# Prologue rebalanced across engines: mixing-weight split, weight low parts, load order and first y halves

A Trainium2 kernel in raw Bass, reviewed for correctness before it was run.

## The reference

~~~python
import numpy as np
import jax
import jax.numpy as jnp
def _softmax(x, axis=-1):
    return jax.nn.softmax(x, axis=axis)
def _gelu(x):
    return jax.nn.gelu(x, approximate=True)
def _silu(x):
    return jax.nn.silu(x)
def _sigmoid(x):
    return jax.nn.sigmoid(x)
def _layernorm(x, axis=-1, eps=1e-05):
    m = jnp.mean(x, axis=axis, keepdims=True)
    v = jnp.var(x, axis=axis, keepdims=True)
    return (x - m) / jnp.sqrt(v + eps)
def _scatter_add(tgt, idx, src, axis=0):
    return tgt.at[idx].add(src)
def _segment_sum(src, seg, n):
    return jax.ops.segment_sum(src, seg, n)
kernel_name = 'mk_adaln_ffn_d1_seqx_r4_35b4e8'
def setup_inputs(seed: int=0):
    np.random.seed(seed)
    _w = jnp.asarray
    def _rec_inputs():
        import jax
        import jax.numpy as jnp
        _rk = jax.random.key(seed)
        x = -0.000125 + 0.9999 * jax.random.normal(jax.random.fold_in(_rk, 1), (128, 64, 1024), jnp.float32)
        _lenS = 64 - jax.random.randint(jax.random.fold_in(_rk, 7), (128,), 0, max(1, 64 // 4) + 1, jnp.int32)
        _lenS2 = 64 - jax.random.randint(jax.random.fold_in(_rk, 8), (128,), 0, max(1, 64 // 4) + 1, jnp.int32)
        cond_128 = 0.0061147 + 1.02565 * jax.random.normal(jax.random.fold_in(_rk, 11), (128, 128), jnp.float32)
        return (x, cond_128)
    x, cond_128 = _rec_inputs()
    def _L0_cond_setup():
        import jax, jax.numpy as jnp
        import numpy as np
        K = 8
        T = 1.0
        D_EMBD = 128
        IN_C = 64
        OUT_C = 64
        BS = 32
        H = 1024
        HID = 128
        key = jax.random.key(seed)
        ks = jax.random.split(key, 10)
        s = lambda fan_in: 1.0 / np.sqrt(fan_in)
        return {'x': jax.random.normal(ks[0], (BS, IN_C, H), dtype=jnp.float32), 'embedding': jax.random.normal(ks[1], (BS, D_EMBD), dtype=jnp.float32), 'W0': jax.random.normal(ks[2], (D_EMBD, HID), dtype=jnp.float32) * s(D_EMBD), 'b0': jnp.zeros((HID,), dtype=jnp.float32), 'W1': jax.random.normal(ks[3], (HID, HID), dtype=jnp.float32) * s(HID), 'b1': jnp.zeros((HID,), dtype=jnp.float32), 'W2': jax.random.normal(ks[4], (HID, K), dtype=jnp.float32) * s(HID), 'b2': jnp.zeros((K,), dtype=jnp.float32), 'weight': jax.random.normal(ks[5], (K, OUT_C, IN_C, 1), dtype=jnp.float32) * s(IN_C), 'bias_k': jax.random.normal(ks[6], (K, OUT_C), dtype=jnp.float32) * 0.1}
    _L0_cond_all = _L0_cond_setup()
    _L0_cond_in = {k: v for k, v in _L0_cond_all.items() if k in ('W0', 'b0', 'W1', 'b1', 'W2', 'b2', 'weight', 'bias_k')}
    del _L0_cond_all
    def _L0_ffn_setup():
        import jax, jax.numpy as jnp
        import numpy as np
        R = 16
        NUM_EXPERTS = 8
        TOP_K = 2
        LORA_ALPHA = 32
        SCALING = LORA_ALPHA / R
        key = jax.random.key(seed)
        ks = jax.random.split(key, 6)
        d_in, d_out = (1024, 1024)
        x = jax.random.normal(ks[0], (4, 512, d_in), dtype=jnp.float32)
        W_base = jax.random.normal(ks[1], (d_out, d_in), dtype=jnp.float32) * 0.02
        b_base = jax.random.normal(ks[2], (d_out,), dtype=jnp.float32) * 0.02
        W_router = jax.random.normal(ks[3], (NUM_EXPERTS, d_in), dtype=jnp.float32) * 0.01
        A = jax.random.normal(ks[4], (NUM_EXPERTS, R, d_in), dtype=jnp.float32) * 0.02
        B = jax.random.normal(ks[5], (NUM_EXPERTS, d_out, R), dtype=jnp.float32) * 0.02
        return {'x': x, 'W_base': W_base, 'b_base': b_base, 'W_router': W_router, 'A': A, 'B': B}
    _L0_ffn_all = _L0_ffn_setup()
    _L0_ffn_in = {k: v for k, v in _L0_ffn_all.items() if k in ('W_base', 'b_base', 'W_router', 'A', 'B')}
    del _L0_ffn_all
    return {'x': x, 'cond_128': cond_128, 'L0_cond_W0': _L0_cond_in['W0'], 'L0_cond_b0': _L0_cond_in['b0'], 'L0_cond_W1': _L0_cond_in['W1'], 'L0_cond_b1': _L0_cond_in['b1'], 'L0_cond_W2': _L0_cond_in['W2'], 'L0_cond_b2': _L0_cond_in['b2'], 'L0_cond_weight': _L0_cond_in['weight'], 'L0_cond_bias_k': _L0_cond_in['bias_k'], 'L0_ffn_W_base': _L0_ffn_in['W_base'], 'L0_ffn_b_base': _L0_ffn_in['b_base'], 'L0_ffn_W_router': _L0_ffn_in['W_router'], 'L0_ffn_A': _L0_ffn_in['A'], 'L0_ffn_B': _L0_ffn_in['B']}
def reference(x, cond_128, L0_cond_W0, L0_cond_b0, L0_cond_W1, L0_cond_b1, L0_cond_W2, L0_cond_b2, L0_cond_weight, L0_cond_bias_k, L0_ffn_W_base, L0_ffn_b_base, L0_ffn_W_router, L0_ffn_A, L0_ffn_B):
    import jax
    import jax.numpy as jnp
    def _L0_cond_ref(x, embedding, W0, b0, W1, b1, W2, b2, weight, bias_k):
        import jax, jax.numpy as jnp
        import numpy as np
        K = 8
        T = 1.0
        D_EMBD = 128
        IN_C = 64
        OUT_C = 64
        BS = 32
        H = 1024
        HID = 128
        h = jax.nn.gelu(embedding @ W0 + b0, approximate=False)
        h = jax.nn.gelu(h @ W1 + b1, approximate=False)
        att = jax.nn.softmax((h @ W2 + b2) / T, axis=-1)
        agg_w = jnp.einsum('bk,koi->boi', att, weight[..., 0])
        agg_b = att @ bias_k
        out = jnp.einsum('boi,bih->boh', agg_w, x) + agg_b[:, :, None]
        return out
    def _L0_ffn_ref(x, W_base, b_base, W_router, A, B):
        import jax, jax.numpy as jnp
        import numpy as np
        R = 16
        NUM_EXPERTS = 8
        TOP_K = 2
        LORA_ALPHA = 32
        SCALING = LORA_ALPHA / R
        orig_shape = x.shape
        d_in = x.shape[-1]
        x_flat = x.reshape(-1, d_in)
        logits = x_flat @ W_router.T
        probs = jax.nn.softmax(logits, axis=-1)
        topk_probs, topk_idx = jax.lax.top_k(probs, TOP_K)
        topk_probs = topk_probs / jnp.sum(topk_probs, axis=-1, keepdims=True)
        onehot = jax.nn.one_hot(topk_idx, NUM_EXPERTS, dtype=x.dtype)
        combine = jnp.einsum('nk,nke->ne', topk_probs, onehot)
        h = jnp.einsum('nd,erd->ner', x_flat, A)
        hw = h * combine[:, :, None]
        expert_out = jnp.einsum('ner,eor->no', hw, B) * SCALING
        base_out = x_flat @ W_base.T + b_base
        out = base_out + expert_out
        return out.reshape(*orig_shape[:-1], W_base.shape[0])
    x = x + _L0_ffn_ref(_L0_cond_ref(x, cond_128, L0_cond_W0, L0_cond_b0, L0_cond_W1, L0_cond_b1, L0_cond_W2, L0_cond_b2, L0_cond_weight, L0_cond_bias_k), L0_ffn_W_base, L0_ffn_b_base, L0_ffn_W_router, L0_ffn_A, L0_ffn_B)
    return x
_drawn_inputs = setup_inputs
def setup_inputs(seed=0):
    import zlib
    import numpy as np
    out = dict(_drawn_inputs(seed))
    spreads = {'L0_cond_b0': (0.0, 0.778), 'L0_cond_b1': (0.0, 0.466), 'L0_cond_b2': (0.0, 0.446)}
    factors = {'L0_ffn_b_base': 2.874}
    for name, (base, spread) in spreads.items():
        noise = np.random.default_rng([zlib.crc32(name.encode()), seed]).standard_normal(out[name].shape)
        drawn = base * np.exp(spread * noise) if base else spread * noise
        out[name] = jnp.asarray(drawn.astype(out[name].dtype))
    for name, factor in factors.items():
        out[name] = (out[name] * factor).astype(out[name].dtype)
    return out
~~~

## The kernel before

This version passed the check below.

~~~python
from contextlib import ExitStack
import numpy as np
import concourse.bass as bass
from concourse import mybir
ALU = mybir.AluOpType
ACT = mybir.ActivationFunctionType
F32 = mybir.dt.float32
F32R = mybir.dt.float32r
U32 = mybir.dt.uint32
AX_X = mybir.AxisListType.X
P = 128
BATCH, CH, D = 128, 64, 1024
HID = 128
KERNELS = 8
EXPERTS, RANK = 8, 16
ER = EXPERTS * RANK
PAIR = P // CH
TILES = BATCH // PAIR
DC = D // P
BANK = 512
AR = ER + EXPERTS
WIDE = AR + D
CUTS = (0, 384, 772, WIDE)
SLOTS = 4
STAGE = 4
STAGE_CHUNKS = 4
LORA_SCALE = 2.0
HALVES = 2
HC = DC // HALVES
HD = D // HALVES
SMALL = {}
_at = 0
for _name, _width in (("condT", BATCH), ("w0", HID), ("b0", 1), ("w1", HID), ("b1", 1), ("w2", KERNELS),
                      ("b2", KERNELS), ("ident", P), ("expert_no", 2 * EXPERTS)):
    SMALL[_name] = slice(_at, _at + _width)
    _at += _width
SMALL_COLS = _at
MIX_COLS = CH + CH * CH
MIX_ROWS, ATT_LO = 40, slice(32, 40)
def out_columns(piece):
    first = max(CUTS[piece], AR)
    return slice(first - AR, CUTS[piece + 1] - AR), slice(first - CUTS[piece], CUTS[piece + 1] - CUTS[piece])
def build(nc, x, small, mix_w, wide, b_base, bT, out):
    x_tiles = x.rearrange("(t p) h -> t p h", p=P)
    out_tiles = out.rearrange("(t p) h -> t p h", p=P)
    agg_w_dram = nc.dram_tensor("agg_w_rows", (BATCH * CH, CH), F32, kind="Internal").ap()
    agg_b_dram = nc.dram_tensor("agg_b_rows", (BATCH * CH,), F32, kind="Internal").ap()
    agg_w_pairs = agg_w_dram.rearrange("(t p) o -> t p o", p=P)
    agg_b_pairs = agg_b_dram.rearrange("(t n) -> t n", n=P)
    with ExitStack() as ctx:
        def sb(name, shape, dt=F32):
            return ctx.enter_context(nc.sbuf_tensor(name, shape, dt))
        def sem(name):
            return ctx.enter_context(nc.semaphore(name))
        w_hi = sb("w_hi", [P, DC, WIDE], F32R)
        w_lo = sb("w_lo", [P, DC, WIDE], F32R)
        b_hi = sb("b_hi", [P, D], F32R)
        b_lo = sb("b_lo", [P, D], F32R)
        bias_out = sb("bias_out", [P, D])
        x_sb = sb("x_sb", [P, SLOTS, D])
        x_hi = sb("x_hi", [P, 2, D], F32R)
        x_lo = sb("x_lo", [P, 2, D], F32R)
        mix = sb("mix", [P, SLOTS, P])
        mix_parts = sb("mix_parts", [P, 2, 2 * P], F32R)
        bias_y = sb("bias_y", [P, SLOTS, P])
        y_sb = sb("y_sb", [P, D])
        y_parts = sb("y_parts", [P, 2 * 2 * D + CH], F32R)
        y_hi = y_parts[:, 0:2 * D].rearrange("p (u n) -> p u n", u=2)
        y_lo = y_parts[:, 2 * D:4 * D].rearrange("p (u n) -> p u n", u=2)
        mix_w_parts = y_parts[0:MIX_ROWS, 0:MIX_COLS]
        logits_sb = sb("logits_sb", [P, EXPERTS])
        top_val = sb("top_val", [P, 8])
        top_gap = sb("top_gap", [P, 1])
        top_idx = sb("top_idx", [P, 8], U32)
        picked = sb("picked", [P, 2, EXPERTS])
        ratio = sb("ratio", [P, 1])
        scaled_sum = sb("scaled_sum", [P, 1])
        first_w = sb("first_w", [P, 1])
        expert_w = sb("expert_w", [P, EXPERTS])
        hw = sb("hw", [P, ER])
        hwT_hi = sb("hwT_hi", [P, P], F32R)
        hwT_lo = sb("hwT_lo", [P, P], F32R)
        small_sb = sb("small_sb", [P, SMALL_COLS])
        w_stage = sb("w_stage", [P, STAGE, STAGE_CHUNKS * (CUTS[3] - CUTS[2])])
        h1T = sb("h1T", [P, BATCH])
        h2T = sb("h2T", [P, BATCH])
        score = sb("score", [P, KERNELS])
        neg_max = sb("neg_max", [P, 1])
        score_exp = sb("score_exp", [P, KERNELS])
        exp_sum = sb("exp_sum", [P, 1])
        exp_inv = sb("exp_inv", [P, 1])
        att = sb("att", [P, MIX_ROWS])
        attT = sb("attT", [MIX_ROWS, BATCH], F32R)
        mix_space = sb("mix_space", [BATCH, MIX_COLS])
        mix_w_raw = mix_space[0:MIX_ROWS, :]
        agg_w = mix_space[:, 0:CH * CH]
        agg_b = sb("agg_b", [BATCH, CH])
        ident = small_sb[:, SMALL["ident"]]
        expert_no = small_sb[:, SMALL["expert_no"]].rearrange("p (s e) -> p s e", s=2)
        ps_main = ctx.enter_context(nc.psum_tensor("ps_main", [P, 2, 3, BANK], F32))
        ps_y = ctx.enter_context(nc.psum_tensor("ps_y", [P, HC, 2, P], F32))
        ps_y_flat = ps_y[:].rearrange("p c k n -> p (c k n)")
        small_in = sem("small_in")
        mix_w_in = sem("mix_w_in")
        w_in = [sem(f"w_in{s}") for s in range(STAGE)]
        bias_out_in = sem("bias_out_in")
        cond_mm = sem("cond_mm")
        gelu_done = sem("gelu_done")
        att_step = sem("att_step")
        score_exped = sem("score_exped")
        mix_w_hi_done = sem("mix_w_hi_done")
        mix_w_lo_done = sem("mix_w_lo_done")
        attT_hi_done = sem("attT_hi_done")
        attT_lo_done = sem("attT_lo_done")
        agg_b_mm = sem("agg_b_mm")
        agg_b_done = sem("agg_b_done")
        agg_mm = sem("agg_mm")
        agg_done = [sem("agg_done_dve"), sem("agg_done_act")]
        agg_b_out = sem("agg_b_out")
        agg_w_out = sem("agg_w_out")
        mix_zeroed = sem("mix_zeroed")
        w_hi_done = sem("w_hi_done")
        w_lo_done = [sem("w_lo_done_dve"), sem("w_lo_done_pool")]
        x_in = [sem(f"x_in{s}") for s in range(SLOTS)]
        mix_in = [sem(f"mix_in{s}") for s in range(SLOTS)]
        bias_y_in = [sem(f"bias_y_in{s}") for s in range(SLOTS)]
        stored = [sem(f"stored{s}") for s in range(SLOTS)]
        x_hi_done = sem("x_hi_done")
        x_lo_done = sem("x_lo_done")
        x_biased = sem("x_biased")
        mix_hi_done = sem("mix_hi_done")
        mix_lo_done = sem("mix_lo_done")
        y_mm = sem("y_mm")
        y_part = sem("y_part")
        y_summed = sem("y_summed")
        y_hi_done = sem("y_hi_done")
        y_lo_done = sem("y_lo_done")
        ar_mm = sem("ar_mm")
        routed = sem("routed")
        ratio_done = sem("ratio_done")
        hw_done = sem("hw_done")
        hwT_mm = sem("hwT_mm")
        hwT_hi_done = sem("hwT_hi_done")
        hwT_lo_done = sem("hwT_lo_done")
        out_mm = sem("out_mm")
        out_done = sem("out_done")
        ROUTE_STEPS = 8
        AGG_BANKS = CH * CH // BANK
        QUARTER = MIX_COLS // 4
        wide_chunks = wide.rearrange("(c p) n -> p c n", p=P)
        weights, stages = [], []
        for k in range(3):
            piece, width = slice(CUTS[k], CUTS[k + 1]), CUTS[k + 1] - CUTS[k]
            for c in range(0, DC, STAGE_CHUNKS):
                part = (slice(None), slice(c, c + STAGE_CHUNKS), piece)
                stages.append(w_stage[:, len(weights) % STAGE, 0:STAGE_CHUNKS * width].rearrange(
                    "p (c n) -> p c n", c=STAGE_CHUNKS))
                weights.append((wide_chunks[part], w_hi[part], w_lo[part]))
        stages.append(w_stage[:, len(weights) % STAGE, 0:D])
        weights.append((bT, b_hi[:], b_lo[:]))
        LOW_BY = [0, 1, 0, 1, 0, 1, 0]
        def staged(n):
            return stages[n]
        def wait_split(eng, n):
            eng.wait_ge(w_lo_done[LOW_BY[n]], LOW_BY[:n + 1].count(LOW_BY[n]))
        def over_tiles(eng, tile):
            with eng.Fori(0, TILES // SLOTS - 1) as turn:
                for s in range(SLOTS):
                    tile(turn * SLOTS + s, s, SLOTS, turn)
            for s in range(SLOTS):
                tile(TILES - SLOTS + s, s, SLOTS - 1 - s, TILES // SLOTS - 1)
        def moved(turn, dmas=1):
            return turn * (16 * dmas) + 16 * dmas
        def halves(t, g):
            return t * HALVES + g + 1
        block = ctx.enter_context(nc.Block())
        @block.sync
        def _(sp):
            def load_mix(s, rows):
                for par in range(PAIR):
                    blk = slice(par * CH, (par + 1) * CH)
                    sp.dma_start(mix[blk, s, blk], rows[blk, :]).then_inc(mix_in[s], 16)
            def load_bias_y(s, t):
                sp.dma_start(bias_y[:, s, :], agg_b_pairs[t].partition_broadcast(P)).then_inc(bias_y_in[s], 16)
            def load_x(t):
                sp.dma_start(x_sb[:, t, :], x_tiles[t]).then_inc(x_in[t], 16)
            def load_weight(n):
                if n >= STAGE:
                    wait_split(sp, n - STAGE)
                sp.dma_start(staged(n), weights[n][0]).then_inc(w_in[n % STAGE], 16)
            sp.dma_start(small_sb[:], small).then_inc(small_in, 16)
            sp.dma_start(mix_w_raw, mix_w).then_inc(mix_w_in, 16)
            load_x(0)
            load_weight(0)
            load_weight(1)
            load_x(1)
            load_weight(2)
            load_weight(3)
            sp.dma_start(bias_out[:], b_base.partition_broadcast(P)).then_inc(bias_out_in, 16)
            sp.wait_ge(agg_b_done, 1)
            sp.dma_start(agg_b_dram.rearrange("(b o) -> b o", b=BATCH), agg_b[:]).then_inc(agg_b_out, 16)
            sp.wait_ge(agg_b_out, 16)
            for t in range(2):
                load_bias_y(t, t)
            sp.wait_ge(mix_zeroed, 1)
            for n in range(2):
                sp.wait_ge(agg_done[n], AGG_BANKS // 2)
            for t in range(2):
                for par in range(PAIR):
                    b, blk = t * PAIR + par, slice(par * CH, (par + 1) * CH)
                    sp.dma_start(mix[blk, t, blk], agg_w[b:b + 1, :].rearrange("b (i o) -> b i o", i=CH)
                                 ).then_inc(mix_in[t], 16)
            load_weight(4)
            load_weight(5)
            load_weight(6)
            sp.dma_start(agg_w_dram.rearrange("(b i) o -> b (i o)", b=BATCH), agg_w).then_inc(agg_w_out, 16)
            for t in range(2, SLOTS):
                load_bias_y(t, t)
                load_x(t)
            sp.wait_ge(agg_w_out, 16)
            for t in range(2, SLOTS):
                load_mix(t, agg_w_pairs[t])
            def tile(t, s, ahead, turn):
                sp.wait_ge(out_done, t + 1)
                sp.dma_start(out_tiles[t], x_sb[:, s, :]).then_inc(stored[s], 16)
                if ahead >= SLOTS:
                    load_mix(s, agg_w_pairs[t + SLOTS])
                    load_bias_y(s, t + SLOTS)
                    sp.wait_ge(stored[s], moved(turn))
                    sp.dma_start(x_sb[:, s, :], x_tiles[t + SLOTS]).then_inc(x_in[s], 16)
            over_tiles(sp, tile)
            for s in range(SLOTS):
                sp.wait_ge(stored[s], 16 * (TILES // SLOTS))
        @block.tensor
        def _(pe):
            def y_products(u, g):
                for j in range(HC):
                    cols = slice((g * HC + j) * P, (g * HC + j + 1) * P)
                    dst = ps_y[:, j, :, :].rearrange("p k n -> p (k n)")
                    nc.tensor.matmul(dst, x_hi[:, u, cols], mix_parts[:, u, :], start=True, stop=False)
                    mm = nc.tensor.matmul(dst, x_lo[:, u, cols], mix_parts[:, u, :], start=False, stop=True)
                mm.then_inc(y_mm, 1)
            def piece_products(u, k, c):
                cols, piece = slice(c * P, (c + 1) * P), slice(CUTS[k], CUTS[k + 1])
                dst = ps_main[:, u, k, 0:CUTS[k + 1] - CUTS[k]]
                nc.tensor.matmul(dst, y_hi[:, u, cols], w_hi[:, c, piece], start=c == 0, stop=False)
                nc.tensor.matmul(dst, y_hi[:, u, cols], w_lo[:, c, piece], start=False, stop=False)
                return nc.tensor.matmul(dst, y_lo[:, u, cols], w_hi[:, c, piece], start=False, stop=c == DC - 1)
            def expert_products(u, stat, mov):
                for k in range(3):
                    res, at = out_columns(k)
                    mm = nc.tensor.matmul(ps_main[:, u, k, at], stat[:], mov[:, res], start=False, stop=True,
                                          skip_group_check=True)
                return mm
            def chain(dst, stat, mov, done):
                nc.tensor.matmul(dst, stat, mov, start=True, stop=True).then_inc(done, 1)
            pe.wait_ge(small_in, 16)
            chain(ps_y_flat[:, 0:BATCH], small_sb[:, SMALL["w0"]], small_sb[:, SMALL["condT"]], cond_mm)
            pe.wait_ge(gelu_done, 1)
            chain(ps_y_flat[:, BANK:BANK + BATCH], small_sb[:, SMALL["w1"]], h1T[:], cond_mm)
            pe.wait_ge(gelu_done, 2)
            chain(ps_y_flat[:, 0:KERNELS], h2T[:], small_sb[:, SMALL["w2"]], cond_mm)
            pe.wait_ge(att_step, 4)
            chain(ps_y_flat[0:MIX_ROWS, BANK:BANK + BATCH], att[:], ident, cond_mm)
            pe.wait_ge(attT_lo_done, 1)
            pe.wait_ge(mix_w_lo_done, 1)
            chain(ps_y_flat[:, 0:CH], attT[:], mix_w_parts[:, 0:CH], agg_b_mm)
            for g in range(AGG_BANKS):
                cols = slice(CH + g * BANK, CH + (g + 1) * BANK)
                pe.wait_ge(mix_w_lo_done, -(-cols.stop // QUARTER))
                if g >= 6:
                    pe.wait_ge(agg_done[g % 2], (g - 6) // 2 + 1)
                chain(ps_main[:, g // 3 % 2, g % 3, :], attT[:], mix_w_parts[:, cols], agg_mm)
            pe.wait_ge(agg_b_done, 1)
            pe.wait_ge(x_lo_done, 1)
            pe.wait_ge(mix_lo_done, 1)
            y_products(0, 0)
            pe.wait_ge(y_summed, 1)
            y_products(0, 1)
            def tile(t, s, ahead, turn):
                u = s % 2
                if ahead >= 1:
                    pe.wait_ge(x_lo_done, t + 2)
                    pe.wait_ge(mix_lo_done, t + 2)
                    pe.wait_ge(y_summed, halves(t, 1))
                    y_products(1 - u, 0)
                for c in range(DC):
                    if c % HC == 0:
                        pe.wait_ge(y_lo_done, halves(t, c // HC))
                        wait_split(pe, c // HC)
                    mm = piece_products(u, 0, c)
                mm.then_inc(ar_mm, 1)
                if ahead >= 1:
                    pe.wait_ge(y_summed, halves(t + 1, 0))
                    y_products(1 - u, 1)
                for n in range(2, 6):
                    wait_split(pe, n)
                for c in range(DC):
                    piece_products(u, 1, c)
                for c in range(DC):
                    if c == DC - 2:
                        pe.wait_ge(hw_done, t + 1)
                        nc.tensor.transpose(ps_main[:, 1 - u, 0, 0:P], hw[:], ident).then_inc(hwT_mm, 1)
                    piece_products(u, 2, c)
                wait_split(pe, 6)
                pe.wait_ge(hwT_hi_done, t + 1)
                expert_products(u, hwT_hi, b_hi)
                expert_products(u, hwT_hi, b_lo)
                pe.wait_ge(hwT_lo_done, t + 1)
                expert_products(u, hwT_lo, b_hi).then_inc(out_mm, 1)
            over_tiles(pe, tile)
        @block.scalar
        def _(act):
            def split_weight(n):
                act.wait_ge(w_in[n % STAGE], 16 * (n // STAGE + 1))
                nc.scalar.copy(weights[n][1], staged(n)).then_inc(w_hi_done, 1)
            def x_high(s):
                nc.scalar.copy(x_hi[:, s % 2, :], x_sb[:, s, :]).then_inc(x_hi_done, 1)
            def mix_high(s):
                nc.scalar.copy(mix_parts[:, s % 2, 0:P], mix[:, s, :]).then_inc(mix_hi_done, 1)
            def y_high(u, g):
                half = slice(g * HD, (g + 1) * HD)
                nc.scalar.copy(y_hi[:, u, half], y_sb[:, half]).then_inc(y_hi_done, 1)
            act.wait_ge(cond_mm, 1)
            nc.scalar.activation(h1T[:], ps_y_flat[:, 0:BATCH], ACT.Gelu,
                                 bias=small_sb[:, SMALL["b0"]]).then_inc(gelu_done, 1)
            act.wait_ge(cond_mm, 2)
            nc.scalar.activation(h2T[:], ps_y_flat[:, BANK:BANK + BATCH], ACT.Gelu,
                                 bias=small_sb[:, SMALL["b1"]]).then_inc(gelu_done, 1)
            act.wait_ge(att_step, 2)
            nc.scalar.activation(score_exp[:], score[:], ACT.Exp, bias=neg_max[:, 0:1],
                                 accum_out=exp_sum[:, 0:1]).then_inc(score_exped, 1)
            act.wait_ge(cond_mm, 4)
            nc.scalar.copy(attT[:], ps_y_flat[0:MIX_ROWS, BANK:BANK + BATCH]).then_inc(attT_hi_done, 1)
            act.wait_ge(x_in[0], 16)
            x_high(0)
            split_weight(0)
            for g in range(1, AGG_BANKS, 2):
                act.wait_ge(agg_mm, g + 1)
                nc.scalar.copy(agg_w[:, g * BANK:(g + 1) * BANK],
                               ps_main[:, g // 3 % 2, g % 3, :]).then_inc(agg_done[1], 1)
            act.wait_ge(x_in[1], 16)
            x_high(1)
            split_weight(1)
            act.wait_ge(mix_in[0], 16 * PAIR)
            mix_high(0)
            act.wait_ge(mix_in[1], 16 * PAIR)
            mix_high(1)
            split_weight(2)
            act.wait_ge(y_summed, 1)
            y_high(0, 0)
            act.wait_ge(y_summed, 2)
            y_high(0, 1)
            for n in range(3, len(weights)):
                split_weight(n)
            def tile(t, s, ahead, turn):
                if ahead >= 1:
                    act.wait_ge(y_summed, halves(t + 1, 0))
                    y_high((s + 1) % 2, 0)
                act.wait_ge(routed, t * ROUTE_STEPS + 3)
                nc.scalar.activation(ratio[:], top_gap[:], ACT.Exp).then_inc(ratio_done, 1)
                if ahead >= 2:
                    n, its_turn = (s + 2) % SLOTS, turn + (s + 2) // SLOTS
                    act.wait_ge(y_mm, halves(t, 1))
                    act.wait_ge(mix_in[n], moved(its_turn, PAIR))
                    mix_high(n)
                    act.wait_ge(x_in[n], moved(its_turn))
                    x_high(n)
                if ahead >= 1:
                    act.wait_ge(y_summed, halves(t + 1, 1))
                    y_high((s + 1) % 2, 1)
                act.wait_ge(hwT_mm, t + 1)
                nc.scalar.copy(hwT_hi[:], ps_main[:, 1 - s % 2, 0, 0:P]).then_inc(hwT_hi_done, 1)
            over_tiles(act, tile)
        @block.gpsimd
        def _(pool):
            nc.gpsimd.memset(mix[:], 0.0).then_inc(mix_zeroed, 1)
            def mix_low(s):
                u = s % 2
                nc.gpsimd.tensor_tensor(mix_parts[:, u, P:2 * P], mix[:, s, :], mix_parts[:, u, 0:P].bitcast(F32),
                                        ALU.subtract).then_inc(mix_lo_done, 1)
            def add_bias(s):
                nc.gpsimd.tensor_tensor(x_sb[:, s, :], x_sb[:, s, :], bias_out[:], ALU.add).then_inc(x_biased, 1)
            def split_weight(n):
                pool.wait_ge(w_hi_done, n + 1)
                nc.gpsimd.tensor_tensor(weights[n][2], staged(n), weights[n][1].bitcast(F32),
                                        ALU.subtract).then_inc(w_lo_done[1], 1)
            split_weight(1)
            pool.wait_ge(mix_hi_done, 1)
            mix_low(0)
            pool.wait_ge(mix_hi_done, 2)
            mix_low(1)
            pool.wait_ge(bias_out_in, 16)
            pool.wait_ge(x_lo_done, 1)
            add_bias(0)
            for n in range(3, len(weights), 2):
                split_weight(n)
            def tile(t, s, ahead, turn):
                if ahead >= 1:
                    pool.wait_ge(x_lo_done, t + 2)
                    add_bias((s + 1) % SLOTS)
                if ahead >= 2:
                    pool.wait_ge(mix_hi_done, t + 3)
                    mix_low((s + 2) % SLOTS)
            over_tiles(pool, tile)
        @block.vector
        def _(dve):
            def split_weight(n):
                dve.wait_ge(w_hi_done, n + 1)
                nc.vector.tensor_tensor(weights[n][2], staged(n), weights[n][1].bitcast(F32),
                                        ALU.subtract).then_inc(w_lo_done[0], 1)
            def x_low(s):
                u = s % 2
                nc.vector.tensor_tensor(x_lo[:, u, :], x_sb[:, s, :], x_hi[:, u, :].bitcast(F32),
                                        ALU.subtract).then_inc(x_lo_done, 1)
            def y_sum(t, s, g):
                half = y_sb[:, g * HD:(g + 1) * HD].rearrange("p (c n) -> p c n", c=HC)
                dve.wait_ge(y_mm, halves(t, g))
                nc.vector.tensor_tensor(half, ps_y[:, :, 0, :],
                                        bias_y[:, s, :].unsqueeze(1).to_broadcast([P, HC, P]),
                                        ALU.add).then_inc(y_part, 1)
                dve.wait_ge(y_part, halves(t, g))
                nc.vector.tensor_tensor(half, ps_y[:, :, 1, :], half, ALU.add).then_inc(y_summed, 1)
            def y_low(t, u, g):
                half = slice(g * HD, (g + 1) * HD)
                dve.wait_ge(y_hi_done, halves(t, g))
                nc.vector.tensor_tensor(y_lo[:, u, half], y_sb[:, half], y_hi[:, u, half].bitcast(F32),
                                        ALU.subtract).then_inc(y_lo_done, 1)
            def mix_w_split(q):
                cols, low = slice(q * QUARTER, (q + 1) * QUARTER), slice(0, KERNELS)
                nc.vector.tensor_copy(mix_w_parts[:, cols], mix_w_raw[:, cols]).then_inc(mix_w_hi_done, 1)
                dve.wait_ge(mix_w_hi_done, q + 1)
                nc.vector.tensor_tensor(mix_w_parts[low, cols], mix_w_raw[low, cols],
                                        mix_w_parts[low, cols].bitcast(F32), ALU.subtract).then_inc(mix_w_lo_done, 1)
            dve.wait_ge(mix_w_in, 16)
            mix_w_split(0)
            mix_w_split(1)
            dve.wait_ge(cond_mm, 3)
            nc.vector.tensor_tensor(score[:], ps_y_flat[:, 0:KERNELS], small_sb[:, SMALL["b2"]],
                                    ALU.add).then_inc(att_step, 1)
            dve.wait_ge(att_step, 1)
            nc.vector.tensor_reduce(neg_max[:], score[:], AX_X, ALU.max, negate=True).then_inc(att_step, 1)
            dve.wait_ge(score_exped, 1)
            nc.vector.reciprocal(exp_inv[:], exp_sum[:]).then_inc(att_step, 1)
            dve.wait_ge(att_step, 3)
            blocks = MIX_ROWS // KERNELS
            nc.vector.tensor_scalar(att[:].rearrange("p (r k) -> p r k", r=blocks),
                                    score_exp[:].unsqueeze(1).to_broadcast([P, blocks, KERNELS]),
                                    exp_inv[:, 0:1], None, ALU.mult).then_inc(att_step, 1)
            dve.wait_ge(attT_hi_done, 1)
            nc.vector.tensor_tensor(attT[ATT_LO, :], ps_y_flat[ATT_LO, BANK:BANK + BATCH],
                                    attT[ATT_LO, :].bitcast(F32), ALU.subtract).then_inc(attT_lo_done, 1)
            mix_w_split(2)
            mix_w_split(3)
            dve.wait_ge(agg_b_mm, 1)
            nc.vector.tensor_copy(agg_b[:], ps_y_flat[:, 0:CH]).then_inc(agg_b_done, 1)
            for g in range(0, AGG_BANKS, 2):
                dve.wait_ge(agg_mm, g + 1)
                nc.vector.tensor_copy(agg_w[:, g * BANK:(g + 1) * BANK],
                                      ps_main[:, g // 3 % 2, g % 3, :]).then_inc(agg_done[0], 1)
            dve.wait_ge(x_hi_done, 1)
            x_low(0)
            split_weight(0)
            dve.wait_ge(x_hi_done, 2)
            x_low(1)
            dve.wait_ge(bias_y_in[0], 16)
            for g in range(HALVES):
                y_sum(0, 0, g)
                y_low(0, 0, g)
            for n in range(2, len(weights), 2):
                split_weight(n)
            def tile(t, s, ahead, turn):
                u = s % 2
                after = (s + 1) % SLOTS
                if ahead >= 1:
                    dve.wait_ge(bias_y_in[after], moved(turn + (s + 1) // SLOTS))
                    y_sum(t + 1, after, 0)
                    y_low(t + 1, 1 - u, 0)
                step = t * ROUTE_STEPS
                logits = ps_main[:, u, 0, ER:AR]
                dve.wait_ge(ar_mm, t + 1)
                nc.vector.tensor_copy(logits_sb[:], logits).then_inc(routed, 1)
                nc.vector.max(top_val[:], logits).then_inc(routed, 1)
                dve.wait_ge(routed, step + 2)
                nc.vector.tensor_tensor(top_gap[:], top_val[:, 1:2], top_val[:, 0:1],
                                        ALU.subtract).then_inc(routed, 1)
                nc.vector.max_index(top_idx[:], top_val[:], logits_sb[:]).then_inc(routed, 1)
                dve.wait_ge(routed, step + 4)
                nc.vector.tensor_tensor(picked[:], expert_no,
                                        top_idx[:, 0:2].unsqueeze(2).to_broadcast([P, 2, EXPERTS]),
                                        ALU.is_equal).then_inc(routed, 1)
                dve.wait_ge(ratio_done, t + 1)
                nc.vector.tensor_scalar(scaled_sum[:], ratio[:], 1.0 / LORA_SCALE, 1.0 / LORA_SCALE,
                                        ALU.mult, ALU.add).then_inc(routed, 1)
                dve.wait_ge(routed, step + 5)
                nc.vector.scalar_tensor_tensor(expert_w[:], picked[:, 1, :], ratio[:, 0:1], picked[:, 0, :],
                                               ALU.mult, ALU.add).then_inc(routed, 1)
                dve.wait_ge(routed, step + 6)
                nc.vector.reciprocal(first_w[:], scaled_sum[:]).then_inc(routed, 1)
                dve.wait_ge(routed, step + 8)
                nc.vector.scalar_tensor_tensor(
                    hw[:].rearrange("p (e r) -> p e r", e=EXPERTS),
                    ps_main[:, u, 0, 0:ER].rearrange("p (e r) -> p e r", e=EXPERTS), first_w[:, 0:1],
                    expert_w[:].unsqueeze(2).to_broadcast([P, EXPERTS, RANK]), ALU.mult, ALU.mult).then_inc(hw_done, 1)
                if ahead >= 1:
                    y_sum(t + 1, after, 1)
                    y_low(t + 1, 1 - u, 1)
                if ahead >= 2:
                    dve.wait_ge(x_hi_done, t + 3)
                    x_low((s + 2) % SLOTS)
                dve.wait_ge(hwT_hi_done, t + 1)
                nc.vector.tensor_tensor(hwT_lo[:], ps_main[:, 1 - u, 0, 0:P], hwT_hi[:].bitcast(F32),
                                        ALU.subtract).then_inc(hwT_lo_done, 1)
                res, at = out_columns(0)
                dve.wait_ge(x_biased, t + 1)
                dve.wait_ge(out_mm, t + 1)
                nc.vector.tensor_tensor(x_sb[:, s, res], ps_main[:, u, 0, at], x_sb[:, s, res], ALU.add)
                rest = x_sb[:, s, res.stop:D].rearrange("p (k n) -> p k n", k=2)
                nc.vector.tensor_tensor(rest, ps_main[:, u, 1:3, out_columns(1)[1]], rest,
                                        ALU.add).then_inc(out_done, 1)
            over_tiles(dve, tile)
def kernel(x, cond_128, L0_cond_W0, L0_cond_b0, L0_cond_W1, L0_cond_b1, L0_cond_W2, L0_cond_b2,
           L0_cond_weight, L0_cond_bias_k, L0_ffn_W_base, L0_ffn_b_base, L0_ffn_W_router, L0_ffn_A, L0_ffn_B):
    import concourse.bacc as bacc
    from concourse.bass_utils import run_bass_kernel_spmd
    def lay(a):
        return np.ascontiguousarray(a)
    x = np.asarray(x)
    small = np.zeros((P, SMALL_COLS), x.dtype)
    small[:, SMALL["condT"]] = np.asarray(cond_128).T
    small[:, SMALL["w0"]] = L0_cond_W0
    small[:, SMALL["b0"]] = np.asarray(L0_cond_b0).reshape(HID, 1)
    small[:, SMALL["w1"]] = L0_cond_W1
    small[:, SMALL["b1"]] = np.asarray(L0_cond_b1).reshape(HID, 1)
    small[:, SMALL["w2"]] = L0_cond_W2
    small[:, SMALL["b2"]] = np.asarray(L0_cond_b2).reshape(1, KERNELS)
    small[:, SMALL["ident"]] = np.eye(P)
    small[:, SMALL["expert_no"]] = np.tile(np.arange(EXPERTS), 2)
    wide = np.concatenate([np.asarray(L0_ffn_A).reshape(ER, D), np.asarray(L0_ffn_W_router),
                           np.asarray(L0_ffn_W_base)], axis=0)
    mix_rows = np.concatenate([L0_cond_bias_k, np.asarray(L0_cond_weight)[..., 0].transpose(0, 2, 1)
                               .reshape(KERNELS, CH * CH)], axis=1)
    mix_w = np.zeros((MIX_ROWS, MIX_COLS), mix_rows.dtype)
    for first in (0, KERNELS, ATT_LO.start):
        mix_w[first:first + KERNELS] = mix_rows
    arrays = {
        "x": lay(x.reshape(BATCH * CH, D)),
        "small": small,
        "mix_w": mix_w,
        "wide": lay(wide.T),
        "b_base": lay(L0_ffn_b_base),
        "bT": lay(np.asarray(L0_ffn_B).transpose(0, 2, 1).reshape(ER, D)),
    }
    nc = bacc.Bacc("TRN2", target_bir_lowering=False, num_devices=1)
    ins = [nc.dram_tensor("in_" + name, a.shape, mybir.dt.from_np(a.dtype), kind="ExternalInput").ap()
           for name, a in arrays.items()]
    out = nc.dram_tensor("result", (BATCH * CH, D), F32, kind="ExternalOutput").ap()
    build(nc, *ins, out)
    run = run_bass_kernel_spmd(nc, [{"in_" + name: a for name, a in arrays.items()}], core_ids=[0])
    return run.results[0]["result"].reshape(x.shape)
~~~

## The change

The change shortens the work before the tile loop. The split of the mixing weights into high and low parts is shared: VectorE takes two quarters, ScalarE and GpSimd take the other two, and the low parts of the wide weights move mostly to GpSimd. The second half of tile 0's y product goes to two idle `ps_main` banks, so that TensorE need not wait for the first half to be summed. Weight loads 5 and 6 are issued after the x loads, and VectorE makes the first two low parts of `mix`.

~~~diff
--- before.py
+++ after.py
@@ -99,18 +99,19 @@
         expert_no = small_sb[:, SMALL["expert_no"]].rearrange("p (s e) -> p s e", s=2)
         ps_main = ctx.enter_context(nc.psum_tensor("ps_main", [P, 2, 3, BANK], F32))
         ps_y = ctx.enter_context(nc.psum_tensor("ps_y", [P, HC, 2, P], F32))
         ps_y_flat = ps_y[:].rearrange("p c k n -> p (c k n)")
+        ps_y_first = ps_main[:, 1, 1:3, :].rearrange("p h (c k n) -> p (h c) k n", k=2, n=P)
         small_in = sem("small_in")
         mix_w_in = sem("mix_w_in")
         w_in = [sem(f"w_in{s}") for s in range(STAGE)]
         bias_out_in = sem("bias_out_in")
         cond_mm = sem("cond_mm")
         gelu_done = sem("gelu_done")
         att_step = sem("att_step")
         score_exped = sem("score_exped")
-        mix_w_hi_done = sem("mix_w_hi_done")
-        mix_w_lo_done = sem("mix_w_lo_done")
+        mix_w_hi_done = [sem("mix_w_hi_done_dve"), sem("mix_w_hi_done_act")]
+        mix_w_lo_done = [sem("mix_w_lo_done_dve"), sem("mix_w_lo_done_pool")]
         attT_hi_done = sem("attT_hi_done")
         attT_lo_done = sem("attT_lo_done")
         agg_b_mm = sem("agg_b_mm")
         agg_b_done = sem("agg_b_done")
@@ -157,9 +158,9 @@
                     "p (c n) -> p c n", c=STAGE_CHUNKS))
                 weights.append((wide_chunks[part], w_hi[part], w_lo[part]))
         stages.append(w_stage[:, len(weights) % STAGE, 0:D])
         weights.append((bT, b_hi[:], b_lo[:]))
-        LOW_BY = [0, 1, 0, 1, 0, 1, 0]
+        LOW_BY = [0, 1, 1, 0, 1, 1, 1]
         def staged(n):
             return stages[n]
         def wait_split(eng, n):
             eng.wait_ge(w_lo_done[LOW_BY[n]], LOW_BY[:n + 1].count(LOW_BY[n]))
@@ -168,8 +169,14 @@
                 for s in range(SLOTS):
                     tile(turn * SLOTS + s, s, SLOTS, turn)
             for s in range(SLOTS):
                 tile(TILES - SLOTS + s, s, SLOTS - 1 - s, TILES // SLOTS - 1)
+        def mix_quarter(q):
+            return slice(q * QUARTER, (q + 1) * QUARTER), q // 2, q % 2 + 1
+        def mix_low_parts(engine, q):
+            cols, low = mix_quarter(q)[0], slice(0, KERNELS)
+            return engine.tensor_tensor(mix_w_parts[low, cols], mix_w_raw[low, cols],
+                                        mix_w_parts[low, cols].bitcast(F32), ALU.subtract)
         def moved(turn, dmas=1):
             return turn * (16 * dmas) + 16 * dmas
         def halves(t, g):
             return t * HALVES + g + 1
@@ -210,14 +217,14 @@
                     b, blk = t * PAIR + par, slice(par * CH, (par + 1) * CH)
                     sp.dma_start(mix[blk, t, blk], agg_w[b:b + 1, :].rearrange("b (i o) -> b i o", i=CH)
                                  ).then_inc(mix_in[t], 16)
             load_weight(4)
-            load_weight(5)
-            load_weight(6)
             sp.dma_start(agg_w_dram.rearrange("(b i) o -> b (i o)", b=BATCH), agg_w).then_inc(agg_w_out, 16)
             for t in range(2, SLOTS):
                 load_bias_y(t, t)
                 load_x(t)
+            load_weight(5)
+            load_weight(6)
             sp.wait_ge(agg_w_out, 16)
             for t in range(2, SLOTS):
                 load_mix(t, agg_w_pairs[t])
             def tile(t, s, ahead, turn):
@@ -232,12 +239,12 @@
             for s in range(SLOTS):
                 sp.wait_ge(stored[s], 16 * (TILES // SLOTS))
         @block.tensor
         def _(pe):
-            def y_products(u, g):
+            def y_products(u, g, into=ps_y):
                 for j in range(HC):
                     cols = slice((g * HC + j) * P, (g * HC + j + 1) * P)
-                    dst = ps_y[:, j, :, :].rearrange("p k n -> p (k n)")
+                    dst = into[:, j, :, :].rearrange("p k n -> p (k n)")
                     nc.tensor.matmul(dst, x_hi[:, u, cols], mix_parts[:, u, :], start=True, stop=False)
                     mm = nc.tensor.matmul(dst, x_lo[:, u, cols], mix_parts[:, u, :], start=False, stop=True)
                 mm.then_inc(y_mm, 1)
             def piece_products(u, k, c):
@@ -262,22 +269,24 @@
             chain(ps_y_flat[:, 0:KERNELS], h2T[:], small_sb[:, SMALL["w2"]], cond_mm)
             pe.wait_ge(att_step, 4)
             chain(ps_y_flat[0:MIX_ROWS, BANK:BANK + BATCH], att[:], ident, cond_mm)
             pe.wait_ge(attT_lo_done, 1)
-            pe.wait_ge(mix_w_lo_done, 1)
+            pe.wait_ge(mix_w_lo_done[0], 1)
             chain(ps_y_flat[:, 0:CH], attT[:], mix_w_parts[:, 0:CH], agg_b_mm)
             for g in range(AGG_BANKS):
                 cols = slice(CH + g * BANK, CH + (g + 1) * BANK)
-                pe.wait_ge(mix_w_lo_done, -(-cols.stop // QUARTER))
+                _, maker, count = mix_quarter(-(-cols.stop // QUARTER) - 1)
+                pe.wait_ge(mix_w_lo_done[maker], count)
                 if g >= 6:
                     pe.wait_ge(agg_done[g % 2], (g - 6) // 2 + 1)
                 chain(ps_main[:, g // 3 % 2, g % 3, :], attT[:], mix_w_parts[:, cols], agg_mm)
             pe.wait_ge(agg_b_done, 1)
             pe.wait_ge(x_lo_done, 1)
             pe.wait_ge(mix_lo_done, 1)
             y_products(0, 0)
-            pe.wait_ge(y_summed, 1)
-            y_products(0, 1)
+            for n in range(2):
+                pe.wait_ge(agg_done[n], AGG_BANKS // 2)
+            y_products(0, 1, into=ps_y_first)
             def tile(t, s, ahead, turn):
                 u = s % 2
                 if ahead >= 1:
                     pe.wait_ge(x_lo_done, t + 2)
@@ -320,38 +329,41 @@
                 nc.scalar.copy(mix_parts[:, s % 2, 0:P], mix[:, s, :]).then_inc(mix_hi_done, 1)
             def y_high(u, g):
                 half = slice(g * HD, (g + 1) * HD)
                 nc.scalar.copy(y_hi[:, u, half], y_sb[:, half]).then_inc(y_hi_done, 1)
+            def mix_w_high(q):
+                cols = mix_quarter(q)[0]
+                nc.scalar.copy(mix_w_parts[:, cols], mix_w_raw[:, cols]).then_inc(mix_w_hi_done[1], 1)
             act.wait_ge(cond_mm, 1)
             nc.scalar.activation(h1T[:], ps_y_flat[:, 0:BATCH], ACT.Gelu,
                                  bias=small_sb[:, SMALL["b0"]]).then_inc(gelu_done, 1)
             act.wait_ge(cond_mm, 2)
             nc.scalar.activation(h2T[:], ps_y_flat[:, BANK:BANK + BATCH], ACT.Gelu,
                                  bias=small_sb[:, SMALL["b1"]]).then_inc(gelu_done, 1)
+            act.wait_ge(mix_w_in, 16)
+            mix_w_high(2)
             act.wait_ge(att_step, 2)
             nc.scalar.activation(score_exp[:], score[:], ACT.Exp, bias=neg_max[:, 0:1],
                                  accum_out=exp_sum[:, 0:1]).then_inc(score_exped, 1)
+            mix_w_high(3)
             act.wait_ge(cond_mm, 4)
             nc.scalar.copy(attT[:], ps_y_flat[0:MIX_ROWS, BANK:BANK + BATCH]).then_inc(attT_hi_done, 1)
             act.wait_ge(x_in[0], 16)
             x_high(0)
-            split_weight(0)
             for g in range(1, AGG_BANKS, 2):
                 act.wait_ge(agg_mm, g + 1)
                 nc.scalar.copy(agg_w[:, g * BANK:(g + 1) * BANK],
                                ps_main[:, g // 3 % 2, g % 3, :]).then_inc(agg_done[1], 1)
+            split_weight(0)
             act.wait_ge(x_in[1], 16)
             x_high(1)
-            split_weight(1)
-            act.wait_ge(mix_in[0], 16 * PAIR)
-            mix_high(0)
-            act.wait_ge(mix_in[1], 16 * PAIR)
-            mix_high(1)
-            split_weight(2)
-            act.wait_ge(y_summed, 1)
-            y_high(0, 0)
-            act.wait_ge(y_summed, 2)
-            y_high(0, 1)
+            for s in range(2):
+                act.wait_ge(mix_in[s], 16 * PAIR)
+                mix_high(s)
+                split_weight(1 + s)
+            for g in range(HALVES):
+                act.wait_ge(y_summed, g + 1)
+                y_high(0, g)
             for n in range(3, len(weights)):
                 split_weight(n)
             def tile(t, s, ahead, turn):
                 if ahead >= 1:
@@ -384,18 +396,20 @@
             def split_weight(n):
                 pool.wait_ge(w_hi_done, n + 1)
                 nc.gpsimd.tensor_tensor(weights[n][2], staged(n), weights[n][1].bitcast(F32),
                                         ALU.subtract).then_inc(w_lo_done[1], 1)
-            split_weight(1)
-            pool.wait_ge(mix_hi_done, 1)
-            mix_low(0)
-            pool.wait_ge(mix_hi_done, 2)
-            mix_low(1)
+            pool.wait_ge(mix_zeroed, 1)
+            for q in range(2, 4):
+                _, maker, count = mix_quarter(q)
+                pool.wait_ge(mix_w_hi_done[maker], count)
+                mix_low_parts(nc.gpsimd, q).then_inc(mix_w_lo_done[maker], 1)
+            pool.wait_ge(mix_w_lo_done[1], 2)
+            for n in range(len(weights)):
+                if LOW_BY[n] == 1:
+                    split_weight(n)
             pool.wait_ge(bias_out_in, 16)
             pool.wait_ge(x_lo_done, 1)
             add_bias(0)
-            for n in range(3, len(weights), 2):
-                split_weight(n)
             def tile(t, s, ahead, turn):
                 if ahead >= 1:
                     pool.wait_ge(x_lo_done, t + 2)
                     add_bias((s + 1) % SLOTS)
@@ -412,64 +426,71 @@
             def x_low(s):
                 u = s % 2
                 nc.vector.tensor_tensor(x_lo[:, u, :], x_sb[:, s, :], x_hi[:, u, :].bitcast(F32),
                                         ALU.subtract).then_inc(x_lo_done, 1)
-            def y_sum(t, s, g):
+            def y_sum(t, s, g, from_=ps_y):
                 half = y_sb[:, g * HD:(g + 1) * HD].rearrange("p (c n) -> p c n", c=HC)
                 dve.wait_ge(y_mm, halves(t, g))
-                nc.vector.tensor_tensor(half, ps_y[:, :, 0, :],
+                nc.vector.tensor_tensor(half, from_[:, :, 0, :],
                                         bias_y[:, s, :].unsqueeze(1).to_broadcast([P, HC, P]),
                                         ALU.add).then_inc(y_part, 1)
                 dve.wait_ge(y_part, halves(t, g))
-                nc.vector.tensor_tensor(half, ps_y[:, :, 1, :], half, ALU.add).then_inc(y_summed, 1)
+                nc.vector.tensor_tensor(half, from_[:, :, 1, :], half, ALU.add).then_inc(y_summed, 1)
             def y_low(t, u, g):
                 half = slice(g * HD, (g + 1) * HD)
                 dve.wait_ge(y_hi_done, halves(t, g))
                 nc.vector.tensor_tensor(y_lo[:, u, half], y_sb[:, half], y_hi[:, u, half].bitcast(F32),
                                         ALU.subtract).then_inc(y_lo_done, 1)
-            def mix_w_split(q):
-                cols, low = slice(q * QUARTER, (q + 1) * QUARTER), slice(0, KERNELS)
-                nc.vector.tensor_copy(mix_w_parts[:, cols], mix_w_raw[:, cols]).then_inc(mix_w_hi_done, 1)
-                dve.wait_ge(mix_w_hi_done, q + 1)
-                nc.vector.tensor_tensor(mix_w_parts[low, cols], mix_w_raw[low, cols],
-                                        mix_w_parts[low, cols].bitcast(F32), ALU.subtract).then_inc(mix_w_lo_done, 1)
+            def mix_w_high(q):
+                cols, maker, count = mix_quarter(q)
+                nc.vector.tensor_copy(mix_w_parts[:, cols], mix_w_raw[:, cols]).then_inc(mix_w_hi_done[maker], 1)
+            def mix_w_low(q):
+                _, maker, count = mix_quarter(q)
+                dve.wait_ge(mix_w_hi_done[maker], count)
+                mix_low_parts(nc.vector, q).then_inc(mix_w_lo_done[maker], 1)
             dve.wait_ge(mix_w_in, 16)
-            mix_w_split(0)
-            mix_w_split(1)
+            mix_w_high(0)
+            mix_w_low(0)
             dve.wait_ge(cond_mm, 3)
             nc.vector.tensor_tensor(score[:], ps_y_flat[:, 0:KERNELS], small_sb[:, SMALL["b2"]],
                                     ALU.add).then_inc(att_step, 1)
             dve.wait_ge(att_step, 1)
             nc.vector.tensor_reduce(neg_max[:], score[:], AX_X, ALU.max, negate=True).then_inc(att_step, 1)
+            mix_w_high(1)
             dve.wait_ge(score_exped, 1)
             nc.vector.reciprocal(exp_inv[:], exp_sum[:]).then_inc(att_step, 1)
             dve.wait_ge(att_step, 3)
             blocks = MIX_ROWS // KERNELS
             nc.vector.tensor_scalar(att[:].rearrange("p (r k) -> p r k", r=blocks),
                                     score_exp[:].unsqueeze(1).to_broadcast([P, blocks, KERNELS]),
                                     exp_inv[:, 0:1], None, ALU.mult).then_inc(att_step, 1)
+            mix_w_low(1)
             dve.wait_ge(attT_hi_done, 1)
             nc.vector.tensor_tensor(attT[ATT_LO, :], ps_y_flat[ATT_LO, BANK:BANK + BATCH],
                                     attT[ATT_LO, :].bitcast(F32), ALU.subtract).then_inc(attT_lo_done, 1)
-            mix_w_split(2)
-            mix_w_split(3)
             dve.wait_ge(agg_b_mm, 1)
             nc.vector.tensor_copy(agg_b[:], ps_y_flat[:, 0:CH]).then_inc(agg_b_done, 1)
+            dve.wait_ge(x_hi_done, 1)
+            x_low(0)
             for g in range(0, AGG_BANKS, 2):
                 dve.wait_ge(agg_mm, g + 1)
                 nc.vector.tensor_copy(agg_w[:, g * BANK:(g + 1) * BANK],
                                       ps_main[:, g // 3 % 2, g % 3, :]).then_inc(agg_done[0], 1)
-            dve.wait_ge(x_hi_done, 1)
-            x_low(0)
             split_weight(0)
             dve.wait_ge(x_hi_done, 2)
             x_low(1)
+            for s in range(2):
+                dve.wait_ge(mix_hi_done, s + 1)
+                nc.vector.tensor_tensor(mix_parts[:, s, P:2 * P], mix[:, s, :], mix_parts[:, s, 0:P].bitcast(F32),
+                                        ALU.subtract).then_inc(mix_lo_done, 1)
             dve.wait_ge(bias_y_in[0], 16)
-            for g in range(HALVES):
-                y_sum(0, 0, g)
-                y_low(0, 0, g)
-            for n in range(2, len(weights), 2):
-                split_weight(n)
+            y_sum(0, 0, 0)
+            y_sum(0, 0, 1, from_=ps_y_first)
+            y_low(0, 0, 0)
+            y_low(0, 0, 1)
+            for n in range(1, len(weights)):
+                if LOW_BY[n] == 0:
+                    split_weight(n)
             def tile(t, s, ahead, turn):
                 u = s % 2
                 after = (s + 1) % SLOTS
                 if ahead >= 1:
~~~

## The check

The check is the build for the chip, then a run in the instruction-level simulator with its race detector on. The run must end, and the outputs must be finite and agree with the reference within bounds. The ways it can end:

A. it passes
B. a data race: two accesses to the same memory (SBUF, PSUM or DRAM) that nothing orders, a PSUM bank conflict among them
C. a semaphore race: a wait that different increments can meet, or an increment or clear that is not ordered with a wait and can change what the wait sees
D. deadlock or hang: instructions wait on each other for ever, whether the build finds the cycle, the simulator stops, or the run times out
E. NaN or inf turns up in an output or on the way
F. wrong values: finite, but they differ from the reference by more than the check allows
G. a read of memory that was never written or still holds another tile's data, or an access out of bounds
H. the build refuses the kernel: no space, an operand or instruction that the hardware rules do not allow, or a check of the builder such as low-precision accumulation
I. the chip stops the program with an error

## The review, before the run

**`mix_w_raw` overlaid by `agg_w` (`mix_space`).** Three engines now read the raw rows, while VectorE and ScalarE overwrite them.
- `QUARTER` is 1040. Matmul g ends at column 64+512(g+1), so g=0 needs quarter 0, g=1,2 quarter 1, g=3,4 quarter 2 and g=5,6,7 quarter 3.
- `mix_quarter` turns these into waits: `mix_w_lo_done[0]` at 1, 2, 2, then `mix_w_lo_done[1]` at 1, 1, 2, 2, 2.
- Matmul 3 spans quarters 1 and 2 but waits only for quarter 2. Matmul 1 already waited for `[0]` at 2, and TensorE runs in order.
- The `agg_w` copy of group g ends at 512(g+1), below the matmul's stop. `agg_mm` therefore implies that every raw reader of those columns is done. Each low part waits for its high part, so ScalarE's raw reads are covered too.

**`mix_w_parts` overlaid by `y_hi`/`y_lo`.** The first y writes follow `y_summed`, which follows `y_mm`, which TensorE raises after all the agg matmuls. This is safe.

**`ps_y_first`.** This is `ps_main[:, 1, 1:3, :]`, with h step 512 and c step 256. The two merge cleanly into four blocks of 256 columns, two per bank, as in `ps_y`.
- Those banks held agg groups 4 (read by VectorE) and 5 (read by ScalarE). TensorE waits for both `agg_done` semaphores at 4 before writing.
- VectorE reads them after `y_mm` reaches 2. TensorE's next step is tile 0, which waits for `y_summed` at 2.
- Tile 0's pieces go to the u=0 banks and the `hwT` transpose to (1,0). Banks (1,1) and (1,2) are next written in tile 1.
- While VectorE sums `ps_y`, TensorE writes other banks, so there is no collision. Each group opens with `start=True`, and the earlier groups are closed.

**`mix_lo_done`.** This deserves the least trust, because it now has two producers: VectorE for counts 1 and 2, then GpSimd from count 3.
- GpSimd's first increment waits for `mix_hi_done` at 3.
- ScalarE makes that in tile 0 after `y_summed` reaches 3. That needs `y_mm` at 3, which TensorE issues only after `mix_lo_done` reaches 2.
- Both VectorE increments and the wait for 2 therefore precede any GpSimd increment. The same chain orders reuse of `mix_parts` slot 0. Slot 1 is ordered through `y_mm` at 4.

**Weight splits.** `LOW_BY` gives VectorE pieces 0 and 3, GpSimd 1, 2, 4, 5 and 6.
- `wait_split` counts are `[0]`: 1, 2 for pieces 0, 3 and `[1]`: 1 to 5 for the rest. Both engines walk their pieces in that order.
- ScalarE raises `w_hi_done` in order 0 to 6. Loads 4, 5 and 6 reuse slots 0, 1 and 2 after splits 0, 1 and 2, and `w_in` reaches 32 only for the second use.

**Hangs.**
- Load 4 needs VectorE split 0, hence ScalarE split 0, which sits after its agg copies.
- Loads 5 and 6 need ScalarE splits 1 and 2, which need `mix_in`, issued earlier by sync.
- GpSimd runs splits 4 to 6 before `add_bias(0)`. These need ScalarE past `y_high`, which needs VectorE's `mix` low parts and TensorE's first products. None depends on `x_biased`.
- VectorE's `x_low(0)` before the agg copies needs only `x_high(0)`, which precedes ScalarE's agg copies. No cycle.

**Same-engine reads after writes.** `mix_w_low` waits for `mix_w_hi_done`. `y_sum` keeps its `y_part` wait. `y_low` waits for `y_hi_done`, after both sums. GpSimd's in-place low part reads data made by ScalarE.

**Build and numerics.** GpSimd touches SBUF only. ScalarE copies into F32R already existed. Within a quarter one engine makes all copies of the high part and the low part subtracts that result, so high plus low stays consistent. Rows 0–7 are replaced only after the high copy. SBUF use is unchanged and two semaphores are added.

Chances: A 0.90, B 0.03, C 0.03, D 0.01, E 0.005, F 0.01, G 0.005, H 0.01, I 0.00.

Forecast: A

## The result

The version failed with a data race.

~~~text
RaceCondition: Single-core race (core 0)
WRITE(y_sb) without proper synchronization with prior op READ(y_sb) which is DVE instruction #24, but this WRITE is only synchronized with DVE instructions through #23.
Prior Instruction I-1559 : DVE TensorTensor wait:S[y_hi_done]>=1 out=[dt.float32r@y_parts_set+2048:[[4160, 128], [1, 512]]] in=[dt.float32@y_sb_set:[[1024, 128], [1, 512]], dt.float32@y_parts_set:[[4160, 128], [1, 512]]] op=AluOpType.subtract  update:S[y_lo_done]++1
Current Instruction I-1583 : DVE TensorTensor wait:S[y_mm]>=R[DVE_tmp_1580] out=[dt.float32@y_sb_set:[[1024, 128], [1, 512]]] in=[dt.float32@ps_y_set:[[1024, 128], [256, 4], [1, 128]], dt.float32@bias_y_set+128:[[512, 128], [0, 4], [1, 128]]] op=AluOpType.add  update:S[y_part]++1
~~~

## The repair

A later version passed the same check. Against the failing version:

~~~diff
--- before.py
+++ after.py
@@ -490,6 +490,7 @@
             for n in range(1, len(weights)):
                 if LOW_BY[n] == 0:
                     split_weight(n)
+            dve.wait_ge(y_lo_done, HALVES)
             def tile(t, s, ahead, turn):
                 u = s % 2
                 after = (s + 1) % SLOTS
~~~

## Why

The fault is in the VectorE prologue. The earlier version looped over the halves, so the order was sum 0, low 0, sum 1, low 1. The change makes it

`y_sum(0, 0, 0)`
`y_sum(0, 0, 1, from_=ps_y_first)`
`y_low(0, 0, 0)`
`y_low(0, 0, 1)`

**The two instructions.** I-1559 waits for `y_hi_done` at 1 and reads the first 512 columns of `y_sb`, so it is `y_low(0, 0, 0)`. I-1583 writes the same columns and reads `bias_y` at +128, which is slot 1. That is the first operation of `y_sum(t + 1, after, 0)` in the copy of `tile` with s=0. The read belongs to tile 0, and the write that follows it is in the first trip, for tile 1.

**The count.** VectorE instructions, counted from 1:
- 1–2: high and low part of quarter 0.
- 3–4: score and maximum.
- 5: high part of quarter 1.
- 6–7: reciprocal and `att`.
- 8: low part of quarter 1.
- 9–10: `attT` low rows and the `agg_b` copy.
- 11: `x_low(0)`.
- 12–15: four `agg_w` copies.
- 16–17: `split_weight(0)` and `x_low(1)`.
- 18–19: two `mix` low parts.
- 20–21 and 22–23: the two sums.
- 24–25: the two `y_low`.
- 26: `split_weight(3)`.

So #24 is `y_low(0, 0, 0)`. #23 is the second operation of `y_sum(0, 0, 1, ...)`, which raises `y_summed` to 2.

**Why the order reaches only #23.** The write waits for `y_mm` at `halves(1, 0)`, which is 3. TensorE raises that in tile 0 with `y_products(1 - u, 0)`, after `pe.wait_ge(y_summed, halves(t, 1))`, a wait for 2. TensorE waits for `y_lo_done` only after those products. The chain from the write back to VectorE therefore ends at #23. No wait on VectorE between #24 and this write depends on `y_lo_done`, and the checker does not take program order between two VectorE instructions as ordering.

In the earlier version `y_low(0, 0, 0)` stood before the operation that raised `y_summed` to 2, so the same chain covered it. The message's phrase "through #23" shows that the checker counts an engine's earlier compute instructions as covered by a later one's increment.

The second half was not exposed. Its rewrite waits for `y_mm` at 4, and TensorE issues those products after `pe.wait_ge(y_lo_done, halves(t, c // HC))` has asked for 2. Inside the loop the old order remains: `y_low(t + 1, 1 - u, 0)` stands before `y_sum(t + 1, after, 1)`. Only the handover from prologue to loop lost its edge.

**The repair** adds `dve.wait_ge(y_lo_done, HALVES)` before the tile loop. Only `y_low` raises `y_lo_done`, and the prologue raises it exactly twice, by #24 and #25. VectorE thus waits for both reads to complete before it rewrites `y_sb`. This is a real completion edge, not a way to quiet the checker. It is the repair's only line, and the whole check then passed.

The new `ps_y_first` banks, the split of the mixing weights, `LOW_BY` and the order of loads are not the missing edge. Dropping TensorE's wait for `y_summed` at 1 is not it either, since the chain ends at 2. Waiting for 1 instead of `HALVES`, or restoring the interleaved order while keeping `ps_y_first`, should also close it; neither was run.

## On a chip

Harm on a chip looks unlikely, but it was not run there. The Trainium skill, "VectorE: DVE Perf Modes", says that a VectorE operation normally waits for the pipe to empty, though one that is not held starts earlier, and that one intervening operation removed the stale same-engine reads it measured; here #25 and #26 stand between the read and the write. Those measurements cover a read after a write, so a write after a read is an inference.

## The review in hindsight

The review forecast A at 0.90 and gave B 0.03. It has no entry for `y_sb`, which is single-buffered, rewritten for every tile, and a tensor whose users were reordered.

The step that went wrong is the paragraph "Same-engine reads after writes." It says "`y_sum` keeps its `y_part` wait. `y_low` waits for `y_hi_done`, after both sums." That closes the read-after-write direction only. It assumed without checking that the next overwrite of `y_sb` was still ordered after `y_low`.

The review already held the needed fact: "TensorE's next step is tile 0, which waits for `y_summed` at 2." From there, the latest VectorE increment behind `y_mm` at 3 is `y_summed` at 2, and in the new order both `y_low` calls come after the operation that gives that value. Asking which wait before the write in `y_sum(t + 1, after, 0)` implies that `y_low(0, 0, 0)` had finished would have shown that there was none.

Its checks of `mix_lo_done`, the `ps_y_first` banks, the weight-split counts and the deadlock paths agree with the repaired version, which passed with those lines unchanged.

## What to carry to other kernels

When instructions on one engine are reordered, list for each moved reader the next write of the same buffer and follow the chain of waits from that write back. A semaphore raised by a later instruction may have covered an earlier reader silently, and moving the reader behind that increment removes the edge. Check the handover from prologue to loop on its own: the loop body may keep the old order while the prologue does not. Check write-after-read as well as read-after-write on a single engine other than TensorE, since this race detector does not count program order there as synchronization.
